# A change to a kernel

A Trainium2 kernel in raw Bass. Each change is traced through the code before it is run; then its result is given, and at the end why.

## The inputs

From the reference program:

~~~python
kernel_name = 'mk_gnn_preln_d4_gnn_r32_3f9e62'
~~~

The reference program's inputs, by name, type and shape:

~~~text
x: float32 [3125, 64]
src: int32 [53125]
dst: int32 [53125]
edge_attr_32: float32 [53125, 32]
edge_attr_64: float32 [53125, 64]
edge_weight: float32 [53125]
edge_weight_n2: float32 [53125]
L0_gnn_u: float32 [16, 1]
L0_gnn_W1: float32 [97, 128]
L0_gnn_b1: float32 [128]
L0_gnn_W2: float32 [128, 64]
L0_gnn_b2: float32 [64]
L1_gnn_W: float32 [64, 512]
L1_gnn_att_src: float32 [8, 64]
L1_gnn_att_dst: float32 [8, 64]
L1_gnn_bias: float32 [64]
L2_gnn_W1_msg: float32 [192, 64]
L2_gnn_b1_msg: float32 [64]
L2_gnn_W2_msg: float32 [64, 64]
L2_gnn_b2_msg: float32 [64]
L2_gnn_W1_upd: float32 [128, 64]
L2_gnn_b1_upd: float32 [64]
L2_gnn_W2_upd: float32 [64, 64]
L2_gnn_b2_upd: float32 [64]
L3_gnn_W: float32 [64, 64]
L3_gnn_b: float32 [64]
L3_gnn_deg_coeff: float32 [2]
L3_gnn_coeff_param: float32 [3]
L3_gnn_scale_param: float32 [1]
~~~

## The kernel

This version passes the check below. Parts that the changes do not touch are left out, as marked.

~~~python
import concourse.bass as bass
from concourse import mybir
from contextlib import ExitStack
F32 = mybir.dt.float32
BF16 = mybir.dt.bfloat16
I32 = mybir.dt.int32
ALU = mybir.AluOpType
ACT = mybir.ActivationFunctionType
AX = mybir.AxisListType
P = 128
N = 3125
E = 53125
NT = 25
NP = NT * P
M = N + E
J = 440
L = P * J
SORT_W = 512
SORT_L = P * SORT_W
CP = L // SORT_W
# ... lines 21 to 26 stand in the diff
H = 8
WIN = 16
NWIN = 196
ACC_W = 200
IB = 14
BODIES = 46
ITEMS = IB * BODIES
R0 = 36
RE = 66
# ... lines 36 to 38 left out
class Kern:
    pass
class Order:
    def __init__(self, name, sb, dram):
# ... lines 43 to 49 left out
        self.key = dram("key" + name, (SORT_L,), I32)
        self.ent = sb("ent" + name, [P, J], I32)
        self.other = sb("other" + name, [P, J], I32)
# ... lines 53 to 55 left out
def build(nc, a, out):
    top = ExitStack()
    with top:
        K = Kern()
        K.nc, K.a, K.out = nc, a, out
        K.semaphores = []
        def sb(n, s, d=F32):
            return top.enter_context(nc.sbuf_tensor(n, s, d))
        def dram(n, s, d=F32):
            return nc.dram_tensor(n, s, d, kind="Internal").ap()
        K.ident = sb("ident", [P, P])
        K.x = sb("x", [P, NT, D])
        K.hn = sb("hn", [P, NT, D])
        K.by_src = Order("s", sb, dram)
        K.by_dst = Order("d", sb, dram)
        K.meta = sb("meta", [P, J, 2], I32)
        K.st = sb("st", [P, D])
        K.nodes = sb("nodes", [P, J])
        K.keepc = sb("keepc", [CP, SORT_W])
        K.nxc = sb("nxc", [CP, 1])
        K.nmc = sb("nmc", [CP, 2])
        K.node0c = sb("node0c", [CP, 1], I32)
        K.nodec = sb("nodec", [CP, SORT_W])
        K.base = sb("base", [P, J])
        K.co = sb("co", [P, 5])
        K.co_parts = sb("co_parts", [P, 8])
        K.item_out = sb("item_out", [1, ITEMS], I32)
        K.body_w = sb("body_w", [1, BODIES], I32)
        K.item_slot = sb("item_slot", [1, ITEMS], I32)
        K.item_first = sb("item_first", [1, BODIES], I32)
        K.srct = sb("srct", [P, J], I32)
        K.cid = sb("cid", [P, SORT_W], I32)
        K.pcol = sb("pcol", [P, 1], I32)
        K.iot = sb("iot", [P, NP])
        K.lower = sb("lower", [NP // 64, NP // 64])
        K.sums0 = dram("sums0", (L, D))
        K.sums2 = dram("sums2", (L, D))
        K.sums3 = dram("sums3", (L, D))
        K.rowsd = dram("rowsd", (P, J, RE), I32)
        K.pairs = dram("pairs", (SORT_L,), I32)
        K.tab1 = dram("tab1", (NP, R1))
# ... lines 97 to 120 stand in the diff
        with nc.sbuf_tensor("wh", [P, NT, R3], F32) as K.wh:
            layer3_gather(K)
            layer3_finish(K)
def renew_semaphores(K):
    K.nc.clear_and_free_semaphores(K.semaphores)
    K.nc.all_engine_barrier()
    K.semaphores = []
class Step:
    def __init__(self, nc, pool_ahead=False, meet=True):
        self.nc, self.pool_ahead, self.meet = nc, pool_ahead, meet
# ... lines 131 to 149 left out
class Phase:
    def __init__(self, K, name):
        self.K, self.nc, self.name, self.st = K, K.nc, name, ExitStack()
# ... lines 153 to 157 left out
    def sb(self, n, s, d=F32):
        return self.st.enter_context(self.nc.sbuf_tensor(f"{self.name}_{n}", s, d))
    def ps(self, n, s=(P, 512), d=F32):
        return self.st.enter_context(self.nc.psum_tensor(f"{self.name}_{n}", list(s), d))
    def sem(self, n):
        s = self.nc.alloc_semaphore(name=f"{self.name}_{n}")
        self.K.semaphores.append(s)
# ... lines 165 to 287 stand in the diff
    with Phase(K, "set" + by.name) as ph:
        key = ph.sb("key", [P, J], I32)
        nxt = ph.sb("nxt", [P, 1], I32)
        nodei = ph.sb("nodei", [P, J], I32)
        lo_i = ph.sb("lo_i", [P, J], I32)
        node = ph.sb("node", [P, J])
        hi = ph.sb("hi", [P, J])
        lo = ph.sb("lo", [P, J])
        t0 = ph.sb("t0", [P, J])
        t1 = ph.sb("t1", [P, J])
# ... lines 298 to 301 left out
        cnt = ph.sb("cnt", [HI, LO])
        run = ph.sb("run", [HI, LO])
        start = ph.sb("start", [HI, LO])
        ones = ph.sb("ones", [HI, LO])
        base = ph.sb("base", [HI, 1])
        endf = ph.sb("endf", [P, NT])
# ... lines 308 to 314 stand in the diff
        keep, node0, fk, nm = by.keep, by.node0, by.fk, by.nm
        with Step(nc, pool_ahead=True) as block:
            @block.sync
            def _(sp):
                sp.dma_start(key[:, :], kd[0:L].rearrange("(p j) -> p j", p=P)).then_inc(loaded, 16)
                with nc.allow_non_contiguous_dma(reason="one value per partition"):
                    sp.dma_start(nxt[:, :], kd[J:J + L].rearrange("(p j) -> p j", p=P)[:, 0:1]).then_inc(loaded, 16)
                sp.wait_ge(d2, 1)
                sp.dma_start(by.endd.rearrange("(h l) -> h l", l=LO), run[:, :]).then_inc(stored, 16)
                sp.dma_start(by.startd.rearrange("(h l) -> h l", l=LO), start[:, :]).then_inc(stored, 16)
                sp.dma_start(by.cntd.rearrange("(h l) -> h l", l=LO), cnt[:, :]).then_inc(stored, 16)
# ... lines 326 to 328 left out
                with nc.allow_non_contiguous_dma(reason="one value per node, once"):
                    sp.dma_start(endf[:, :], ends).then_inc(lded, 16)
                    sp.dma_start(by.cnt[:, 0:NT - 1], counts[:, 0:NT - 1]).then_inc(lded, 16)
                    sp.dma_start(by.cnt[0:N - (NT - 1) * P, NT - 1:], counts[0:N - (NT - 1) * P, NT - 1:]).then_inc(lded, 16)
                sp.wait_ge(lded, 48)
            @block.vector
            def _(dve):
# ... lines 336 to 345 left out
                else:
                    v.tensor_scalar(ent[:, :], key[:, :], 0xFFFF, None, ALU.bitwise_and)
                    v.tensor_scalar(nxt[:, :], nxt[:, :], 0xFFFF, None, ALU.bitwise_and)
                    v.drain().then_inc(by.indexed, 1)
# ... lines 350 to 404 left out
            def _(pe):
                pe.wait_ge(dn, 1)
                nc.tensor.matmul(hist[0:HI, 0:LO], zero[:, 0:HI], zero[:, :], start=True, stop=False).then_inc(used, 2)
                with pe.Fori(0, NBLK // 2) as it:
                    for s in range(2):
                        pe.wait_ge(hot, it * 2 + s + 1)
                        for j in range(TB):
                            last = nc.tensor.matmul(hist[0:HI, 0:LO], one_hi[:, s, j, :], one_lo[:, s, j, :],
# ... lines 413 to 421 left out
class Ring:
    def __init__(self, ph, width, dt=F32, size=RING, rows=True):
        self.size = size
        self.rows = ph.sb("rows", [P, size, TB, width], dt) if rows else None
        self.idx = ph.sb("ring_idx", [P, size, TB], I32)
        self.indexed = ph.sem("indexed")
        self.gathered = [ph.sem(f"gathered{s}") for s in range(size)]
        self.begun = ph.sem("begun")
def block_cols(it, s, size=RING):
    return bass.ds((it * size + s) * TB, TB)
def gather_rounds(nc, pool, ring, table, idx, freed, taken=None):
    def body(it, first):
        for s in range(ring.size):
# ... lines 435 to 445 left out
            if not first:
                for sem, per in freed:
                    pool.wait_ge(sem[s], it * per)
            pool.sem_inc(ring.begun, 1)
            for j in range(TB):
                nc.gpsimd.indirect_dma_start(
                    out=ring.rows[:, s, j, :], out_offset=None, in_=table,
                    in_offset=bass.IndirectOffsetOnAxis(ap=ring.idx[:, s, j:j + 1], axis=0)
                ).then_inc(ring.gathered[s], 16)
# ... lines 455 to 467 left out
def layer0_pass(K):
    nc = K.nc
    half = D // 2
    with Phase(K, "l0g") as ph:
        rows = ph.sb("rows", [P, J, R0], I32)
        gathered = [ph.sem(f"gathered{b}") for b in range(NBLK)]
        begun = ph.sem("begun")
        list_setup(K, K.by_src)
        with Step(nc, pool_ahead=True) as block:
            @block.gpsimd
            def _(pool):
                pool.wait_ge(K.by_src.indexed, 1)
                pool.sem_inc(begun, 1)
                for j in range(J):
                    nc.gpsimd.indirect_dma_start(
# ... lines 483 to 490 stand in the diff
            kb = ph.sb("kb", [P, TB])
            mb = ph.sb("mb", [P, TB])
            nb = ph.sb("nb", [P, TB])
            scanned = [ph.sem(f"scanned{s}") for s in range(RING)]
            stored = [ph.sem(f"stored{s}") for s in range(RING)]
            out = K.sums0.rearrange("(p j) d -> p j d", p=P)
            with Step(nc, pool_ahead=True) as block:
                @block.sync
                def _(sp):
                    def body(it, first):
                        for s in range(RING):
                            sp.wait_ge(scanned[s], it + 1)
                            sp.dma_start(out[:, block_cols(it, s), :], sums[:, s]).then_inc(stored[s], 16)
                    rounds(sp, body)
                    for s in range(RING):
                        sp.wait_ge(stored[s], NBLK // RING * 16)
                @block.scalar
                def _(act):
                    for b in range(NBLK):
                        act.wait_ge(gathered[b], TB * 16)
                    nc.scalar.copy(K.by_src.other[:, :], rows[:, :, half + 2])
                    nc.scalar.copy(K.meta[:, :, :], rows[:, :, half:half + 2])
                @block.vector
                def _(dve):
# ... lines 515 to 517 left out
                    for b in range(NBLK):
                        s, js = b % RING, slice(b * TB, (b + 1) * TB)
                        r = rows[:, js, 0:half].bitcast(F32)
                        dve.wait_ge(gathered[b], TB * 16)
# ... lines 522 to 535 left out
def collect(K, by, table, nsum, res, pool_ahead=False):
    nc = K.nc
    with Phase(K, "col" + table.tensor.name) as ph:
        sel = ph.sb("sel", [P, NP])
# ... lines 540 to 550 left out
        ready, begun, made, pm, got = ph.sems("ready", "begun", "made", "pm", "got")
        nm, fk, end = by.nm, by.fk, by.end
        with Step(nc, pool_ahead) as block:
            @block.gpsimd
            def _(pool):
                pool.wait_ge(ready, 1)
                pool.sem_inc(begun, 1)
                for w in range(NT):
                    nc.gpsimd.indirect_dma_start(out=res[:, w, :], out_offset=None, in_=table,
                                                 in_offset=bass.IndirectOffsetOnAxis(ap=end[:, w:w + 1], axis=0)).then_inc(got, 16)
# ... lines 561 to 613 left out
def node_dense(K, name, feat, F, w1, hid, func, b1, w2, put, w1d=None, pool_ahead=False):
# ... lines 615 to 617 left out
    with Phase(K, name) as ph:
# ... lines 619 to 624 left out
        loaded, turned, moved, first, acted, second, used = ph.sems(
            "loaded", "turned", "moved", "first", "acted", "second", "used")
        two = w2 is not None
        nl = (w1 is not None) + 2 * two
        C = D if two else hid
        with Step(nc, pool_ahead) as block:
# ... lines 631 to 641 left out
            def _(pe):
                for t in range(n_groups + 2):
# ... lines 644 to 652 left out
                    if 1 <= t <= n_groups:
# ... lines 654 to 660 left out
                        else:
                            if u >= 2:
                                pe.wait_ge(used, u - 1)
                            for k in range(n):
                                last = nc.tensor.matmul(pc[u % 2][:, k * C:(k + 1) * C], ft[:, u % 2, k * P:(k + 1) * P], W1[:, :],
                                                        start=True, stop=True)
                            last.then_inc(second, 1)
                    if two and t >= 2:
# ... lines 669 to 672 left out
                        for k in range(groups[u][1]):
                            last = nc.tensor.matmul(pc[u % 2][:, k * C:(k + 1) * C], ht[:, u % 2, k * P:(k + 1) * P], W2[:, :],
# ... lines 675 to 695 left out
            def _(dve):
                for t, (w, n) in enumerate(groups):
                    dve.wait_ge(second, t + 1)
                    put(nc.vector, slice(w, w + n), pc[t % 2][:, 0:n * C].rearrange("p (w c) -> p w c", c=C)).then_inc(used, 1)
def normalise(K, name, pool_ahead=False):
# ... lines 701 to 730 left out
            def _(act):
                act.wait_ge(d1, 1)
                nc.scalar.sqrt(var[:, :], var[:, :]).then_inc(rooted, 1)
def layer0_finish(K):
    nc = K.nc
    with Phase(K, "l0f") as ph:
        res = ph.sb("res", [P, NT, D])
        feat = ph.sb("feat", [P, NT, 97])
        b2 = ph.sb("b2", [P, D])
        u0 = ph.sb("u0", [P, 1])
# ... lines 741 to 746 stand in the diff
            def _(sp):
                sp.dma_start(b2[:, :], K.a["L0_gnn_b2"].unsqueeze(0).to_broadcast([P, D])).then_inc(loaded, 16)
                sp.dma_start(u0[:, :], K.a["L0_gnn_u"][0:1, :].to_broadcast([P, 1])).then_inc(loaded, 16)
            @block.vector
            def _(dve):
                v = nc.vector
                dve.wait_ge(loaded, 32)
                wide = lambda t, n: t.unsqueeze(2).to_broadcast([P, NT, n])
                v.tensor_scalar(m[:, :, 0], K.by_src.cnt[:, :], 1.0, None, ALU.max)
                v.tensor_scalar(m[:, :, 1], K.by_src.cnt[:, :], 0.0, None, ALU.is_gt)
# ... lines 757 to 768 left out
    with Phase(K, "t1") as ph:
        W = ph.sb("W", [D, H, D])
        at = ph.sb("at", [D, 2, H, D])
# ... lines 772 to 774 left out
        loaded = ph.sem("loaded")
        with Step(nc, True) as block:
            @block.sync
            def _(sp):
                sp.dma_start(W[:, :, :], K.a["L1_gnn_W"].rearrange("k (h c) -> k h c", h=H)).then_inc(loaded, 16)
                for i, n in enumerate(("L1_gnn_att_src", "L1_gnn_att_dst")):
                    sp.dma_start(at[:, i], K.a[n].unsqueeze(0).to_broadcast([D, H, D])).then_inc(loaded, 16)
            @block.vector
            def _(dve):
# ... lines 784 to 791 left out
                for i in range(2):
                    v.tensor_reduce(V[:, i * H:(i + 1) * H], pr[:, i], AX.X, ALU.add)
        def put(v, w, ps):
            return v.tensor_copy(tab[:, w, D + 1:D + 17], ps)
        node_dense(K, "t1m", K.hn, D, None, 2 * H, None, None, None, put, w1d=V, pool_ahead=True)
        store_table(K, K.tab1, tab)
def store_table(K, table, tab, pool_ahead=False):
    nc = K.nc
    with Phase(K, "st" + table.tensor.name) as ph:
        stored = ph.sem("stored")
        with Step(nc, pool_ahead) as block:
            @block.sync
# ... lines 804 to 839 stand in the diff
    nc = K.nc
    with Phase(K, "s2t") as ph:
        keyc = ph.sb("keyc", [CP, SORT_W], I32)
        nodei = ph.sb("nodei", [CP, SORT_W], I32)
        srci = ph.sb("srci", [CP, SORT_W], I32)
        srcf = ph.sb("srcf", [CP, SORT_W])
        nxt = ph.sb("nxt", [CP, 1], I32)
        same = ph.sb("same", [CP, 1])
        turn = ph.ps("turn")
        loaded, ready, turned = ph.sems("loaded", "ready", "turned")
        with Step(nc, True) as block:
            @block.sync
            def _(sp):
                sp.dma_start(keyc[:, :], K.pairs[0:L].rearrange("(p j) -> p j", p=CP)).then_inc(loaded, 16)
                with nc.allow_non_contiguous_dma(reason="one value per partition"):
                    sp.dma_start(nxt[:, :], K.pairs[SORT_W:SORT_W + L].rearrange("(p j) -> p j", p=CP)[:, 0:1]).then_inc(loaded, 16)
            @block.vector
            def _(dve):
# ... lines 858 to 866 left out
                v.drain().then_inc(ready, 1)
# ... lines 868 to 874 left out
                dve.wait_ge(turned, 1)
# ... lines 876 to 878 left out
            def _(pe):
                pe.wait_ge(ready, 1)
                for g in range(4):
                    last = nc.tensor.transpose(turn[:, g * P:g * P + CP], srcf[:, g * P:(g + 1) * P], K.ident[0:CP, 0:CP])
                last.then_inc(turned, 1)
def layer1_gather(K):
    nc = K.nc
    with Phase(K, "l1g") as ph:
        ring = Ring(ph, R1)
        kept = [ph.sem(f"kept{s}") for s in range(RING)]
        stored = [ph.sem(f"stored{s}") for s in range(RING)]
        with Step(nc, True, meet=False) as block:
            @block.gpsimd
            def _(pool):
                gather_rounds(nc, pool, ring, K.tab1, K.srct, [(kept, 1), (stored, 16)])
            @block.scalar
            def _(act):
                def body(it, first):
                    for s in range(RING):
                        act.wait_ge(ring.gathered[s], (it + 1) * TB * 16)
                        act.dma_start(K.g1[:, block_cols(it, s), :], ring.rows[:, s, :, 0:D + 1]).then_inc(stored[s], 16)
                        nc.scalar.copy(K.atp[:, block_cols(it, s), :], ring.rows[:, s, :, D + 1:D + 17]).then_inc(kept[s], 1)
# ... lines 901 to 915 stand in the diff
            @block.vector
            def _(dve):
                dve.wait_ge(loaded, 16)
                nc.vector.tensor_scalar(K.by_dst.ent[:, :], key[:, :], 0xFFFF, None, ALU.bitwise_and)
                nc.vector.drain().then_inc(K.by_dst.indexed, 1)
def layer1_softmax(K):
    nc = K.nc
    W = SORT_W
    with Phase(K, "l1s") as ph:
        A = ph.sb("A", [CP, 2 * H, W])
        F = K.F
        first = ph.sb("first", [P, R1])
# ... lines 928 to 932 left out
        last = ph.sb("last", [CP, H])
# ... lines 934 to 938 left out
        turned, moved, got, made, crossed, ready, expd, begin, begun = ph.sems(
            "turned", "moved", "got", "made", "crossed", "ready", "expd", "begin", "begun")
        with Step(nc, True) as block:
            @block.gpsimd
            def _(pool):
                pool.wait_ge(begin, 1)
                pool.sem_inc(begun, 1)
                nc.gpsimd.indirect_dma_start(out=first[0:CP, :], out_offset=None, in_=K.tab1,
                                             in_offset=bass.IndirectOffsetOnAxis(ap=K.node0c[:, 0:1], axis=0)).then_inc(got, 16)
# ... lines 948 to 966 left out
            def _(act):
                for r in range(2 * H):
                    act.wait_ge(turned, r + 1)
                    nc.scalar.copy(A[:, r, :], bank[r % 4][0:CP, :]).then_inc(moved, 1)
                for h in range(H):
                    act.wait_ge(ready, h + 1)
                    nc.scalar.activation(F[:, h, :], F[:, h, :], ACT.Exp).then_inc(expd, 1)
# ... lines 974 to 1038 left out
def layer1_items(K):
    nc = K.nc
    HI = ITEMS // 2
# ... lines 1042 to 1050 left out
        first = ph.sb("first", [1, BODIES])
# ... lines 1052 to 1057 left out
        far, loaded, compared, counted, selected, spread = ph.sems(
            "far", "loaded", "compared", "counted", "selected", "spread")
        with Step(nc, True) as block:
            @block.sync
            def _(sp):
                st = K.by_dst.startd.rearrange("(w s) -> w s", s=WIN)
                sp.wait_ge(far, 1)
                with nc.allow_non_contiguous_dma(reason="one value per window"):
                    sp.dma_start(wst[:, 0:1], st[1:1 + P, 0:1]).then_inc(loaded, 16)
                    sp.dma_start(wst[0:NWIN - 1 - P, 1:2], st[1 + P:NWIN, 0:1]).then_inc(loaded, 16)
# ... lines 1068 to 1140 left out
def layer1_spread(K):
    nc = K.nc
    HI = ITEMS // 2
# ... lines 1144 to 1148 left out
            def _(dve):
                for i in range(4):
                    nc.vector.memset(K.acc[:, i * ACC_W // 4:(i + 1) * ACC_W // 4, :], 0.0)
# ... lines 1152 to 1162 left out
            def _(act):
                for n in range(2 * H):
                    h, i = n // 2, n % 2
                    act.wait_ge(spread, n + 1)
                    nc.scalar.copy(K.item_ex[:, h, i * HI:(i + 1) * HI], bank[n % 4][:, 0:HI]).then_inc(kept, 1)
def layer1_sums(K):
    nc = K.nc
    with Phase(K, "l1a") as ph:
# ... lines 1171 to 1177 left out
        SPAN = 7 * (D + 1)
# ... lines 1179 to 1246 left out
        W = ph.sb("W", [D, H * D])
        nrm = ph.sb("nrm", [P, 2, H, D])
        at = ph.sb("at", [D, 2, H, 8, WIN])
        pt = [[ph.ps(f"pt{i}{j}") for j in range(2)] for i in range(2)]
        po = [ph.ps(f"po{i}") for i in range(2)]
        loaded, scaled, turned, moved, times, added = ph.sems("loaded", "scaled", "turned", "moved", "times", "added")
        with Step(nc, True) as block:
            @block.sync
            def _(sp):
                sp.dma_start(bias[:, :], K.a["L1_gnn_bias"].unsqueeze(0).to_broadcast([P, D])).then_inc(loaded, 16)
                sp.dma_start(W[:, :], K.a["L1_gnn_W"]).then_inc(loaded, 16)
                sp.wait_ge(loaded, 32)
# ... lines 1259 to 1311 left out
        W = ph.sb("W", [D, R2])
        tab = ph.sb("tab", [P, NT, R2])
        b1 = ph.sb("b1", [P, R2])
        loaded = ph.sem("loaded")
        with Step(nc, True) as block:
            @block.sync
            def _(sp):
                sp.dma_start(W[:, :].rearrange("k (i d) -> k i d", i=2),
                             K.a["L2_gnn_W1_msg"][D:3 * D, :].rearrange("(i k) d -> k i d", i=2)).then_inc(loaded, 16)
                sp.dma_start(b1[:, 0:D], K.a["L2_gnn_b1_msg"].unsqueeze(0).to_broadcast([P, D])).then_inc(loaded, 16)
                sp.wait_ge(loaded, 32)
            @block.vector
            def _(dve):
                nc.vector.memset(b1[:, D:], 0.0)
# ... lines 1326 to 1333 left out
        loaded, d1, d2, a1, a2 = ph.sems("loaded", "d1", "d2", "a1", "a2")
        with Step(nc, meet=False) as block:
            @block.sync
            def _(sp):
                row = lambda n, k: K.a[n].unsqueeze(0).to_broadcast([P, k])
                sp.dma_start(co[:, 0:3], row("L3_gnn_coeff_param", 3)).then_inc(loaded, 16)
                sp.dma_start(co[:, 4:6], row("L3_gnn_deg_coeff", 2)).then_inc(loaded, 16)
                sp.dma_start(co[:, 6:7], row("L3_gnn_scale_param", 1)).then_inc(loaded, 16)
                sp.wait_ge(loaded, 48)
# ... lines 1343 to 1385 left out
def layer2_gather(K):
    nc = K.nc
    GRP = 4
    G = TB // GRP
# ... lines 1390 to 1392 left out
        ring = Ring(ph, R2)
        u = ph.sb("u", [P, RING, TB, RE], I32)
        wm = ph.sb("wm", [D, D])
        at = ph.sb("at", [D, 2, GRP * P])
# ... lines 1397 to 1399 left out
        loaded, turned, moved, times, projected = ph.sems("loaded", "turned", "moved", "times", "projected")
        sums = ph.sb("sums", [P, RING, TB, D])
        first = ph.sb("first", [P, R2])
# ... lines 1403 to 1406 left out
        fetched, mixed, acted, scanned, freed, stored = (
            [ph.sem(f"{n}{s}") for s in range(RING)] for n in ("fetched", "mixed", "acted", "scanned", "freed", "stored"))
# ... lines 1409 to 1412 left out
            def _(pool):
                nc.gpsimd.indirect_dma_start(out=first[:, :], out_offset=None, in_=K.tab2,
                                             in_offset=bass.IndirectOffsetOnAxis(ap=K.by_dst.node0[:, 0:1], axis=0)).then_inc(got, 16)
                gather_rounds(nc, pool, ring, K.tab2, None, [(freed, 1)], taken=(fetched, u))
# ... lines 1417 to 1523 left out
        loaded = ph.sem("loaded")
# ... lines 1525 to 1527 left out
            def _(sp):
                for t, n in ((b2m, "L2_gnn_b2_msg"), (b2u, "L2_gnn_b2_upd")):
                    sp.dma_start(t[:, :], K.a[n].unsqueeze(0).to_broadcast([P, D])).then_inc(loaded, 16)
                sp.dma_start(W2m[:, :], K.a["L2_gnn_W2_msg"]).then_inc(loaded, 16)
                sp.wait_ge(loaded, 48)
# ... lines 1533 to 1560 left out
        W = ph.sb("W", [D, D])
        sq = ph.sb("sq", [P, NT, D])
        loaded, d1, a3 = ph.sems("loaded", "d1", "a3")
        with Step(nc) as block:
            @block.sync
            def _(sp):
                sp.dma_start(b[:, :], K.a["L3_gnn_b"].unsqueeze(0).to_broadcast([P, D])).then_inc(loaded, 16)
                sp.dma_start(W[:, :], K.a["L3_gnn_W"]).then_inc(loaded, 16)
                sp.wait_ge(loaded, 32)
# ... lines 1570 to 1574 left out
            def _(dve):
                v = nc.vector
                v.tensor_tensor(sq[:, :, :], wh[:, :, 0:D], wh[:, :, 0:D], ALU.mult)
                v.memset(wh[:, :, C1:], 0.0)
                v.drain()
                v.tensor_reduce(wh[:, :, D], sq[:, :, :], AX.X, ALU.add)
                v.drain().then_inc(d1, 1)
            @block.scalar
            def _(act):
                act.wait_ge(d1, 1)
                nc.scalar.sqrt(wh[:, :, D], wh[:, :, D]).then_inc(a3, 1)
                act.wait_ge(a3, 1)
        store_table(K, K.tab3, wh)
    with Phase(K, "l3g") as ph:
        ring = Ring(ph, R3)
# ... lines 1590 to 1592 left out
        first = ph.sb("first", [P, R3])
# ... lines 1594 to 1598 left out
        neg = ph.sb("neg", [P, TB])
        bb = ph.sb("bb", [P, TB])
        got = ph.sem("got")
        scanned, freed, stored = ([ph.sem(f"{n}{s}") for s in range(RING)] for n in ("scanned", "freed", "stored"))
# ... lines 1603 to 1605 left out
            def _(pool):
                nc.gpsimd.indirect_dma_start(out=first[:, :], out_offset=None, in_=K.tab3,
                                             in_offset=bass.IndirectOffsetOnAxis(ap=K.by_src.node0[:, 0:1], axis=0)).then_inc(got, 16)
                gather_rounds(nc, pool, ring, K.tab3, K.by_src.other, [(freed, 1)])
# ... lines 1610 to 1671 left out
        done, stored = ph.sems("done", "stored")
# ... lines 1673 to 1686 left out
            def _(sp):
                sp.wait_ge(done, 1)
                sp.dma_start(K.out[0:(NT - 1) * P, :].rearrange("(w p) d -> p w d", p=P), K.x[:, 0:NT - 1, :]).then_inc(stored, 16)
                sp.dma_start(K.out[(NT - 1) * P:N, :], K.x[0:N - (NT - 1) * P, NT - 1, :]).then_inc(stored, 16)
                sp.wait_ge(stored, 32)
# ... lines 1692 to 1722 left out
~~~

## The check

Each version is built for the chip and then run in the instruction-level simulator with its race detector on. The run must end, and the outputs must be finite and agree with the reference within bounds. A version can fail by a data race, a semaphore race, a deadlock, NaN or inf, wrong values, a read of memory that it has not written, or a refusal by the build. The simulator fills memory that was never written with NaN and refuses most reads of bytes that still belong to an earlier tile.

## Change 1, to the kernel above

~~~diff
--- before.py
+++ after.py
@@ -21,6 +21,7 @@
 TB = 44
 NBLK = J // TB
 RING = 2
+EDGES_FIRST = 6
 BIG = 3.4028235e38
 KEY_ONE = 1 << 28
 D = 64
@@ -97,24 +98,23 @@
         K.tab2 = dram("tab2", (NP, R2))
         K.tab3 = dram("tab3", (NP, R3))
         K.g1 = dram("g1", (P, J, D + 1))
-        sort_keys(K, "s", K.a["nodess"], K.by_src.key, first=True)
-        layer0_pass(K)
-        layer0_finish(K)
+        sort_sources(K)
         with Phase(K, "ep") as ph:
-            ring = Ring(ph, RE, I32)
-            with nc.sbuf_tensor("F", [CP, H, SORT_W], F32) as K.F, \
-                    nc.sbuf_tensor("item_rel", [P, ITEMS], F32) as K.item_rel, \
-                    nc.sbuf_tensor("sel", [P, 4, ITEMS], F32) as K.sel:
-                with nc.sbuf_tensor("atp", [P, J, 2 * H], F32) as K.atp:
-                    layer1_gather(K)
-                    layer1_softmax(K)
-                edge_gathers(K, ph, ring)
-                with nc.sbuf_tensor("acc", [P, ACC_W, D + 1], F32) as K.acc:
-                    with nc.sbuf_tensor("item_ex", [P, H, ITEMS], F32) as K.item_ex:
-                        layer1_spread(K)
-                        layer1_sums(K)
-                    layer1_finish(K)
-            layer2_tables(K)
+            K.edges = EdgeRows(ph)
+            layer0_pass(K)
+            layer0_finish(K)
+        with nc.sbuf_tensor("F", [CP, H, SORT_W], F32) as K.F, \
+                nc.sbuf_tensor("item_rel", [P, ITEMS], F32) as K.item_rel, \
+                nc.sbuf_tensor("sel", [P, 4, ITEMS], F32) as K.sel:
+            with nc.sbuf_tensor("atp", [P, J, 2 * H], F32) as K.atp:
+                layer1_gather(K)
+                layer1_softmax(K)
+            with nc.sbuf_tensor("acc", [P, ACC_W, D + 1], F32) as K.acc:
+                with nc.sbuf_tensor("item_ex", [P, H, ITEMS], F32) as K.item_ex:
+                    layer1_spread(K)
+                    layer1_sums(K)
+                layer1_finish(K)
+        layer2_tables(K)
         renew_semaphores(K)
         layer2_gather(K)
         layer2_finish(K)
@@ -165,123 +165,177 @@
         return s
     def sems(self, *names):
         return [self.sem(n) for n in names]
-def sort_keys(K, name, nodes, key, first=False, pairs=False, alone=False):
+def sort_signs(v, K, bits, sgn, flip, neg):
+    for b in range(7):
+        v.tensor_scalar(bits[:, b:b + 1], K.pcol[:, :], b, 1, ALU.logical_shift_right, ALU.bitwise_and)
+    v.drain()
+    v.tensor_scalar(sgn[:, 0:7], bits[:, 0:7], -2.0, 1.0, ALU.mult, ALU.add)
+    v.memset(sgn[:, 7:8], 1.0)
+    v.drain()
+    v.tensor_tensor(flip[:, 0:7], sgn[:, 1:8], sgn[:, 0:7], ALU.mult)
+    v.tensor_scalar(neg[:, :], sgn[:, 0:1], -1.0, None, ALU.mult)
+    v.drain()
+def sort_turns():
+    return [k for k in range(10, 17) for b in (k - 1, 8)]
+def sort_network(v, dve, X, sgn, flip, neg, ready, swapped):
+    n = X[0].shape[1] // SORT_W
+    cur, spare = X
+    turn = 0
+    for k in range(1, 17):
+        v.drain()
+        if k <= 8:
+            half = 2 ** (k - 1)
+            w = cur[:, :].rearrange("p (a x) -> p a x", x=4 * half)
+            part = w[:, :, 2 * half:] if k == 1 else w[:, :, half:3 * half]
+            v.tensor_scalar(part, part, -1.0, None, ALU.mult)
+        elif k == 9:
+            w = cur[:, :].rearrange("p (n x) -> p n x", n=n)
+            v.tensor_scalar(w[:, :, 0:256], w[:, :, 0:256], sgn[:, 0:1], None, ALU.mult)
+            v.tensor_scalar(w[:, :, 256:512], w[:, :, 256:512], neg[:, 0:1], None, ALU.mult)
+        else:
+            v.tensor_scalar(cur[:, :], cur[:, :], flip[:, k - 10:k - 9], None, ALU.mult)
+        for b in range(k - 1, -1, -1):
+            if k >= 10 and b in (k - 1, 8):
+                v.drain().then_inc(ready, 1)
+                turn += 1
+                dve.wait_ge(swapped, turn)
+                cur, spare = spare, cur
+            else:
+                v.drain()
+            d = 2 ** (b - 9) if b >= 9 else 2 ** b
+            s = cur[:, :].rearrange("p (a two d) -> p a two d", two=2, d=d)
+            t = spare[:, :].rearrange("p (a two d) -> p a two d", two=2, d=d)
+            v.tensor_tensor(t[:, :, 0, :], s[:, :, 0, :], s[:, :, 1, :], ALU.min)
+            v.tensor_tensor(t[:, :, 1, :], s[:, :, 0, :], s[:, :, 1, :], ALU.max)
+            cur, spare = spare, cur
+    v.drain()
+    return cur
+def turn_buffers(X):
+    side = 0
+    for k in range(1, 17):
+        for b in range(k - 1, -1, -1):
+            if k >= 10 and b in (k - 1, 8):
+                yield X[side], X[1 - side]
+                side = 1 - side
+            side = 1 - side
+def turn_blocks(nc, pe, X, turn_ps, ident, ready, turned):
+    n = X[0].shape[1] // SORT_W
+    for m, (c, t) in enumerate(turn_buffers(X)):
+        pe.wait_ge(ready, m + 1)
+        for h in range(n):
+            for g in range(4):
+                at = h * SORT_W + g * P
+                last = nc.tensor.transpose(turn_ps[m % 2][h][:, g * P:(g + 1) * P], c[:, at:at + P], ident)
+        last.then_inc(turned, 1)
+def keep_turned(nc, act, X, turn_ps, turned, swapped):
+    n = X[0].shape[1] // SORT_W
+    for m, (c, t) in enumerate(turn_buffers(X)):
+        act.wait_ge(turned, m + 1)
+        for h in range(n):
+            last = nc.scalar.copy(t[:, h * SORT_W:(h + 1) * SORT_W], turn_ps[m % 2][h][:, :])
+        last.then_inc(swapped, 1)
+def sort_sources(K):
     nc = K.nc
     W = SORT_W
-    with Phase(K, "sort" + name) as ph:
+    with Phase(K, "sorts") as ph:
         raw = ph.sb("raw", [P, W], I32)
-        other = ph.sb("other", [P, 2, W], I32) if pairs else None
         X = [ph.sb("x0", [P, W]), ph.sb("x1", [P, W])]
         bits = ph.sb("bits", [P, 8], I32)
         sgn = ph.sb("sgn", [P, 8])
         flip = ph.sb("flip", [P, 8])
         neg = ph.sb("neg", [P, 1])
-        turn_ps = [ph.ps(f"turn{i}") for i in range(2)]
-        loaded, consts, cleared, step, turned, swapped, done_, stored = ph.sems(
-            "loaded", "consts", "cleared", "step", "turned", "swapped", "done", "stored")
-        swaps = []
-        with Step(nc, pool_ahead=not first) as block:
+        turn_ps = [[ph.ps(f"turn{i}")] for i in range(2)]
+        loaded, consts, cleared, ready, turned, swapped, done_, stored = ph.sems(
+            "loaded", "consts", "cleared", "ready", "turned", "swapped", "done", "stored")
+        with Step(nc) as block:
             @block.gpsimd
             def _(pool):
-                if first:
-                    nc.gpsimd.iota(K.cid[:, :], [[1, W]], base=KEY_ONE, channel_multiplier=W)
-                    nc.gpsimd.memset(K.x[:, NT - 1, :], 0.0).then_inc(cleared, 1)
-                    nc.gpsimd.memset(K.ident[:, :], 0.0).then_inc(cleared, 1)
-                    pool.wait_ge(cleared, 2)
-                    nc.gpsimd.affine_select(out=K.ident[:, :], in_=K.ident[:, :], compare_op=ALU.not_equal, fill=1.0,
-                                            base=0, pattern=[[-1, P]], channel_multiplier=1)
-                    nc.gpsimd.iota(K.pcol[:, :], [[1, 1]], base=0, channel_multiplier=1).then_inc(consts, 1)
-                    nc.gpsimd.iota(K.iot[:, :], [[1, NP]], base=0, channel_multiplier=0, allow_small_or_imprecise_dtypes=True)
-                    nc.gpsimd.memset(K.lower[:, :], 0.0).then_inc(cleared, 1)
-                    pool.wait_ge(cleared, 3)
-                    nc.gpsimd.affine_select(out=K.lower[:, :], in_=K.lower[:, :], compare_op=ALU.is_ge, fill=1.0,
-                                            base=0, pattern=[[-1, NP // 64]], channel_multiplier=1)
-            @block.vector
-            def _(dve):
-                n = 0
-                def did(ins):
-                    nonlocal n
-                    n += 1
-                    ins.then_inc(step, 1)
-                def settle():
-                    dve.wait_ge(step, n)
-                if first:
-                    dve.wait_ge(consts, 1)
-                dve.wait_ge(loaded, 48 if pairs else 16)
-                for b in range(7):
-                    did(nc.vector.tensor_scalar(bits[:, b:b + 1], K.pcol[:, :], b, 1, ALU.logical_shift_right, ALU.bitwise_and))
-                did(nc.vector.tensor_scalar(raw[:, :], raw[:, :], 13 if pairs else 16, None, ALU.logical_shift_left))
-                settle()
-                did(nc.vector.tensor_scalar(sgn[:, 0:7], bits[:, 0:7], -2.0, 1.0, ALU.mult, ALU.add))
-                did(nc.vector.memset(sgn[:, 7:8], 1.0))
-                if pairs:
-                    did(nc.vector.tensor_tensor(other[:, 0, :], other[:, 0, :], other[:, 1, :], ALU.bitwise_or))
-                    settle()
-                low = other[:, 0, :] if pairs else K.cid[:, :]
-                did(nc.vector.tensor_tensor(X[0][:, :].bitcast(I32), raw[:, :], low, ALU.bitwise_or))
-                settle()
-                did(nc.vector.tensor_tensor(flip[:, 0:7], sgn[:, 1:8], sgn[:, 0:7], ALU.mult))
-                did(nc.vector.tensor_scalar(neg[:, :], sgn[:, 0:1], -1.0, None, ALU.mult))
-                settle()
-                cur, spare = X
-                for k in range(1, 17):
-                    if k <= 8:
-                        half = 2 ** (k - 1)
-                        v = cur[:, :].rearrange("p (a x) -> p a x", x=4 * half)
-                        part = v[:, :, 2 * half:] if k == 1 else v[:, :, half:3 * half]
-                        did(nc.vector.tensor_scalar(part, part, -1.0, None, ALU.mult))
-                    elif k == 9:
-                        did(nc.vector.tensor_scalar(cur[:, 0:256], cur[:, 0:256], sgn[:, 0:1], None, ALU.mult))
-                        did(nc.vector.tensor_scalar(cur[:, 256:512], cur[:, 256:512], neg[:, 0:1], None, ALU.mult))
-                    else:
-                        did(nc.vector.tensor_scalar(cur[:, :], cur[:, :], flip[:, k - 10:k - 9], None, ALU.mult))
-                    settle()
-                    for b in range(k - 1, -1, -1):
-                        if k >= 10 and b in (k - 1, 8):
-                            swaps.append((cur, spare, n))
-                            if alone:
-                                dve.wait_ge(turned, len(swaps))
-                                did(nc.vector.tensor_copy(spare[:, :], turn_ps[(len(swaps) - 1) % 2][:, :]))
-                                settle()
-                            else:
-                                dve.wait_ge(swapped, len(swaps))
-                            cur, spare = spare, cur
-                        d = 2 ** (b - 9) if b >= 9 else 2 ** b
-                        s = cur[:, :].rearrange("p (a two d) -> p a two d", two=2, d=d)
-                        t = spare[:, :].rearrange("p (a two d) -> p a two d", two=2, d=d)
-                        did(nc.vector.tensor_tensor(t[:, :, 0, :], s[:, :, 0, :], s[:, :, 1, :], ALU.min))
-                        did(nc.vector.tensor_tensor(t[:, :, 1, :], s[:, :, 0, :], s[:, :, 1, :], ALU.max))
-                        settle()
-                        cur, spare = spare, cur
-                nc.vector.tensor_scalar(raw[:, :], cur[:, :].bitcast(I32), KEY_ONE - 1, None,
-                                        ALU.bitwise_and).then_inc(done_, 1)
+                nc.gpsimd.iota(K.cid[:, :], [[1, W]], base=KEY_ONE, channel_multiplier=W)
+                nc.gpsimd.iota(K.pcol[:, :], [[1, 1]], base=0, channel_multiplier=1).then_inc(consts, 1)
+                nc.gpsimd.memset(K.x[:, NT - 1, :], 0.0).then_inc(cleared, 1)
+                nc.gpsimd.memset(K.ident[:, :], 0.0).then_inc(cleared, 1)
+                pool.wait_ge(cleared, 2)
+                nc.gpsimd.affine_select(out=K.ident[:, :], in_=K.ident[:, :], compare_op=ALU.not_equal, fill=1.0,
+                                        base=0, pattern=[[-1, P]], channel_multiplier=1).then_inc(consts, 1)
+                nc.gpsimd.iota(K.iot[:, :], [[1, NP]], base=0, channel_multiplier=0, allow_small_or_imprecise_dtypes=True)
+                nc.gpsimd.memset(K.lower[:, :], 0.0).then_inc(cleared, 1)
+                pool.wait_ge(cleared, 3)
+                nc.gpsimd.affine_select(out=K.lower[:, :], in_=K.lower[:, :], compare_op=ALU.is_ge, fill=1.0,
+                                        base=0, pattern=[[-1, NP // 64]], channel_multiplier=1)
+            @block.vector
+            def _(dve):
+                v = nc.vector
+                dve.wait_ge(consts, 1)
+                sort_signs(v, K, bits, sgn, flip, neg)
+                dve.wait_ge(loaded, 16)
+                v.tensor_scalar(raw[:, :], raw[:, :], 16, None, ALU.logical_shift_left)
+                v.drain()
+                v.tensor_tensor(X[0][:, :].bitcast(I32), raw[:, :], K.cid[:, :], ALU.bitwise_or)
+                v.drain()
+                cur = sort_network(v, dve, X, sgn, flip, neg, ready, swapped)
+                v.tensor_scalar(raw[:, :], cur[:, :].bitcast(I32), KEY_ONE - 1, None, ALU.bitwise_and).then_inc(done_, 1)
             @block.tensor
             def _(pe):
-                if first:
-                    pe.wait_ge(consts, 1)
-                for m, (c, t, at) in enumerate(swaps):
-                    pe.wait_ge(step, at)
-                    for g in range(4):
-                        last = nc.tensor.transpose(turn_ps[m % 2][:, g * P:(g + 1) * P], c[:, g * P:(g + 1) * P], K.ident[:, :])
-                    last.then_inc(turned, 1)
+                pe.wait_ge(consts, 2)
+                turn_blocks(nc, pe, X, turn_ps, K.ident[:, :], ready, turned)
             @block.scalar
             def _(act):
-                for m, (c, t, at) in enumerate(() if alone else swaps):
-                    act.wait_ge(turned, m + 1)
-                    nc.scalar.copy(t[:, :], turn_ps[m % 2][:, :]).then_inc(swapped, 1)
-            @block.sync
-            def _(sp):
-                sp.dma_start(raw[:, :], nodes.rearrange("(p f) -> p f", p=P)).then_inc(loaded, 16)
-                if pairs:
-                    sp.dma_start(other[:, 0, :], K.a["srcs"].rearrange("(p f) -> p f", p=P)).then_inc(loaded, 16)
-                    sp.dma_start(other[:, 1, :], K.a["edge_bits"].rearrange("(p f) -> p f", p=P)).then_inc(loaded, 16)
-                if first:
-                    sp.dma_start(K.x[:, 0:NT - 1, :], K.a["x"][0:(NT - 1) * P, :].rearrange("(w p) d -> p w d", p=P)).then_inc(stored, 16)
-                    sp.wait_ge(cleared, 2)
-                    sp.dma_start(K.x[0:N - (NT - 1) * P, NT - 1, :], K.a["x"][(NT - 1) * P:N, :]).then_inc(stored, 16)
+                keep_turned(nc, act, X, turn_ps, turned, swapped)
+            @block.sync
+            def _(sp):
+                sp.dma_start(raw[:, :], K.a["nodess"].rearrange("(p f) -> p f", p=P)).then_inc(loaded, 16)
+                sp.dma_start(K.x[:, 0:NT - 1, :], K.a["x"][0:(NT - 1) * P, :].rearrange("(w p) d -> p w d", p=P)).then_inc(stored, 16)
+                sp.wait_ge(cleared, 2)
+                sp.dma_start(K.x[0:N - (NT - 1) * P, NT - 1, :], K.a["x"][(NT - 1) * P:N, :]).then_inc(stored, 16)
                 sp.wait_ge(done_, 1)
-                sp.dma_start(key.rearrange("(p f) -> p f", p=P), raw[:, :]).then_inc(stored, 16)
-                sp.wait_ge(stored, 48 if first else 16)
+                sp.dma_start(K.by_src.key.rearrange("(p f) -> p f", p=P), raw[:, :]).then_inc(stored, 16)
+                sp.wait_ge(stored, 48)
+def sort_destinations(K):
+    nc = K.nc
+    W = SORT_W
+    with Phase(K, "sortd") as ph:
+        raw = ph.sb("raw", [P, W], I32)
+        node = ph.sb("node", [P, 2, W], I32)
+        other = ph.sb("other", [P, 2, W], I32)
+        X = [ph.sb("x0", [P, 2 * W]), ph.sb("x1", [P, 2 * W])]
+        bits = ph.sb("bits", [P, 8], I32)
+        sgn = ph.sb("sgn", [P, 8])
+        flip = ph.sb("flip", [P, 8])
+        neg = ph.sb("neg", [P, 1])
+        turn_ps = [[ph.ps(f"turn{i}{h}") for h in range(2)] for i in range(2)]
+        loaded, ready, turned, swapped, done_, stored = ph.sems(
+            "loaded", "ready", "turned", "swapped", "done", "stored")
+        with Step(nc, pool_ahead=True) as block:
+            @block.vector
+            def _(dve):
+                v = nc.vector
+                sort_signs(v, K, bits, sgn, flip, neg)
+                dve.wait_ge(loaded, 48)
+                v.tensor_scalar(node[:, 0, :], raw[:, :], 13, None, ALU.logical_shift_left)
+                v.tensor_scalar(node[:, 1, :], raw[:, :], 16, None, ALU.logical_shift_left)
+                v.tensor_tensor(other[:, 0, :], other[:, 0, :], other[:, 1, :], ALU.bitwise_or)
+                v.drain()
+                v.tensor_tensor(X[0][:, 0:W].bitcast(I32), node[:, 0, :], other[:, 0, :], ALU.bitwise_or)
+                v.tensor_tensor(X[0][:, W:].bitcast(I32), node[:, 1, :], K.cid[:, :], ALU.bitwise_or)
+                v.drain()
+                cur = sort_network(v, dve, X, sgn, flip, neg, ready, swapped)
+                v.tensor_scalar(node[:, :, :].rearrange("p t w -> p (t w)"), cur[:, :].bitcast(I32), KEY_ONE - 1, None,
+                                ALU.bitwise_and).then_inc(done_, 1)
+            @block.tensor
+            def _(pe):
+                turn_blocks(nc, pe, X, turn_ps, K.ident[:, :], ready, turned)
+            @block.scalar
+            def _(act):
+                keep_turned(nc, act, X, turn_ps, turned, swapped)
+            @block.sync
+            def _(sp):
+                sp.dma_start(raw[:, :], K.a["nodesd"].rearrange("(p f) -> p f", p=P)).then_inc(loaded, 16)
+                sp.dma_start(other[:, 0, :], K.a["srcs"].rearrange("(p f) -> p f", p=P)).then_inc(loaded, 16)
+                sp.dma_start(other[:, 1, :], K.a["edge_bits"].rearrange("(p f) -> p f", p=P)).then_inc(loaded, 16)
+                sp.wait_ge(done_, 1)
+                sp.dma_start(K.pairs.rearrange("(p f) -> p f", p=P), node[:, 0, :]).then_inc(stored, 16)
+                sp.dma_start(K.by_dst.key.rearrange("(p f) -> p f", p=P), node[:, 1, :]).then_inc(stored, 16)
+                sp.wait_ge(stored, 32)
 def list_setup(K, by):
     nc = K.nc
     HI, LO = 50, 64
@@ -308,7 +362,7 @@
         hist = ph.ps("hist")
         basep = ph.ps("basep")
         loaded, hot, used, dn, d2, p2, stored, lded = ph.sems("loaded", "hot", "used", "dn", "d2", "p2", "stored", "lded")
-        by.indexed = ph.sem("indexed")
+        by.indexed = ph.sem("indexed") if by is K.by_src else K.by_dst_indexed
         ent = by.ent
         pairs = by is K.by_dst
         kd = K.pairs if pairs else by.key
@@ -483,8 +537,10 @@
                         out=rows[:, j, :], out_offset=None, in_=K.a["rec_s"],
                         in_offset=bass.IndirectOffsetOnAxis(ap=K.by_src.ent[:, j:j + 1], axis=0)
                     ).then_inc(gathered[j // TB], 16)
-        sort_keys(K, "p", K.a["nodesd"], K.pairs, pairs=True)
+                K.edges.gather(nc, pool, range(0, EDGES_FIRST))
+        sort_destinations(K)
         list_setup(K, K.by_dst)
+        edge_order(K)
         src_to_tiles(K)
         with Phase(K, "l0s") as ph:
             sums = ph.sb("sums", [P, RING, TB, D])
@@ -741,6 +797,10 @@
         m = ph.sb("m", [P, NT, 2])
         loaded = ph.sem("loaded")
         collect(K, K.by_src, K.sums0, D // 2, res, True)
+        with Step(nc, meet=False) as block:
+            @block.gpsimd
+            def _(pool):
+                K.edges.gather(nc, pool, range(EDGES_FIRST, NBLK))
         half = D // 2
         with Step(nc, True) as block:
             @block.sync
@@ -804,36 +864,32 @@
             def _(sp):
                 sp.dma_start(table.rearrange("(w p) r -> p w r", p=P), tab[:, :, :]).then_inc(stored, 16)
                 sp.wait_ge(stored, 16)
-def edge_gathers(K, ph, ring):
-    nc = K.nc
-    stored = [ph.sem(f"stored{s}") for s in range(RING)]
-    with Step(nc, meet=False) as block:
-        @block.gpsimd
-        def _(pool):
-            def store(it, s):
-                pool.wait_ge(ring.gathered[s], (it + 1) * TB * 16)
-                nc.gpsimd.dma_start(K.rowsd[:, block_cols(it, s), :], ring.rows[:, s]).then_inc(stored[s], 16)
-            def gather(it, s, first):
-                nc.gpsimd.tensor_copy(ring.idx[:, s, :], K.by_dst.ent[:, block_cols(it, s)]).then_inc(ring.indexed, 1)
-                pool.wait_ge(ring.indexed, it * RING + s + 1)
-                if not first:
-                    pool.wait_ge(stored[s], it * 16)
-                pool.sem_inc(ring.begun, 1)
-                for j in range(TB):
-                    nc.gpsimd.indirect_dma_start(
-                        out=ring.rows[:, s, j, :], out_offset=None, in_=K.a["rec_d"],
-                        in_offset=bass.IndirectOffsetOnAxis(ap=ring.idx[:, s, j:j + 1], axis=0)
-                    ).then_inc(ring.gathered[s], 16)
-            pool.wait_ge(K.by_dst.indexed, 1)
-            gather(0, 0, True)
-            gather(0, 1, True)
-            store(0, 0)
-            with pool.Fori(1, NBLK // RING) as it:
-                gather(it, 0, False)
-                store(it - 1, 1)
-                gather(it, 1, False)
-                store(it, 0)
-            store(NBLK // RING - 1, 1)
+class EdgeRows:
+    def __init__(self, ph):
+        ph.K.by_dst_indexed = ph.sem("by_dst_indexed")
+        self.K, self.ring = ph.K, Ring(ph, RE, I32)
+        self.stored = [ph.sem(f"stored{s}") for s in range(RING)]
+    def gather(self, nc, pool, blocks):
+        K, ring, stored = self.K, self.ring, self.stored
+        def store(b):
+            s = b % RING
+            pool.wait_ge(ring.gathered[s], (b // RING + 1) * TB * 16)
+            nc.gpsimd.dma_start(K.rowsd[:, b * TB:(b + 1) * TB, :], ring.rows[:, s]).then_inc(stored[s], 16)
+        pool.wait_ge(K.by_dst_indexed, 1)
+        for b in blocks:
+            s = b % RING
+            if b >= RING:
+                pool.wait_ge(stored[s], b // RING * 16)
+            pool.sem_inc(ring.begun, 1)
+            for j in range(TB):
+                nc.gpsimd.indirect_dma_start(
+                    out=ring.rows[:, s, j, :], out_offset=None, in_=K.a["rec_d"],
+                    in_offset=bass.IndirectOffsetOnAxis(ap=K.by_dst.ent[:, b * TB + j:b * TB + j + 1], axis=0)
+                ).then_inc(ring.gathered[s], 16)
+            if b > blocks[0]:
+                store(b - 1)
+        store(blocks[-1])
+        if blocks[-1] == NBLK - 1:
             for s in range(RING):
                 pool.wait_ge(stored[s], NBLK // RING * 16)
 def src_to_tiles(K):
@@ -901,15 +957,13 @@
                 rounds(act, body)
                 for s in range(RING):
                     act.wait_ge(stored[s], NBLK // RING * 16)
-        sort_keys(K, "e", K.a["nodesd"], K.by_dst.key, alone=True)
-        edge_order(K)
         layer1_items(K)
 def edge_order(K):
     nc = K.nc
     with Phase(K, "eo") as ph:
         key = ph.sb("key", [P, J], I32)
         loaded = ph.sem("loaded")
-        with Step(nc, True, meet=False) as block:
+        with Step(nc, True) as block:
             @block.sync
             def _(sp):
                 sp.dma_start(key[:, :], K.by_dst.key[0:L].rearrange("(p j) -> p j", p=P)).then_inc(loaded, 16)
~~~

### Trace

1. Hunks in order.
 - Constants: `EDGES_FIRST = 6` is added.
 - `build`: `sort_sources` replaces the first sort. Phase "ep" now wraps only `layer0_pass` and `layer0_finish`. Layer 1 and `layer2_tables` move outside it, and `edge_gathers` goes.
 - Sorts: `sort_keys` splits into helpers, `sort_sources` (one 512-wide half, 2 PSUM banks) and `sort_destinations` (two halves in `X` [P, 1024], 4 banks, `raw`/`node`/`other`). Drains replace `step` counts.
 - `list_setup`: `by.indexed` for by_dst becomes `K.by_dst_indexed`.
 - `layer0_pass`: the pool appends edge blocks 0..5, and `sort_destinations` and `edge_order` run here.
 - `layer0_finish`: an added `meet=False` step gathers blocks 6..9.
 - `EdgeRows`: ring of 2 slots, `stored` semaphores, unrolled.
 - `layer1_gather`: the third sort and `edge_order` leave. `edge_order` now meets.

2. Is the network still a sort on two halves? At k<=8 the sign period is `4 * half`, at most 512, so it never straddles a half. k=9 views `(n x)` with n=2, x=512 and signs 0:256 and 256:512 of each. Turned stages use d = 2**(b-9), at most 64. k=16 uses `flip[:, 6]` = sgn[7]*sgn[6] with sgn[7]=1, which restores the plain sign. The pairing `(a two d)` divides 1024 at d=256. The values match the old network applied to each half.

3. Do PE, ACT and DVE agree on the buffers? `turn_buffers` yields `X[side], X[1-side]`, flips once for a turn and once per stage. `sort_network` swaps `cur, spare` at the same points. Before k=10 there are 45 swaps, so cur is X[1] in both. k=10,b=9 turns X[1] into X[0], the compare writes X[1]; b=8 turns X[1] into X[0] again. Fourteen turns, so `ready` and `swapped` both end at 14.

4. Are the turns ordered? DVE runs `v.drain().then_inc(ready, 1)`, PE waits `m + 1` and reads c, its last transpose raises `turned`, ACT waits and writes t, DVE waits `swapped`. In a middle trip DVE then overwrites the buffer PE read, and PE has finished because ACT waited on it. PE reaches bank pair m%2 again only after `swapped` passed both m and m+1. No bank is shared by two engines at once.

5. In the wide sort ACT issues two copies and only the second carries `then_inc(swapped, 1)`. Does it vouch for the first? The Trainium skill's page on the tensor engine gives ScalarE as a strict FIFO, and its PSUM page says engine-attached updates fire on completion. Unlike the sequencer nop that the PSUM page warns of, the increment rides on an engine copy behind the first. That is the thinnest ordering here, but the queue order supports it.

6. Same-engine order on DVE: multiply, drain, min and max, drain. Min and max write different columns of t and only read s. In `sort_signs`, bits, then sgn with the column 7 memset, then flip and neg are each split by a drain. The passing code also relies on `v.drain()` between dependent vector instructions, as in `sq` and then `tensor_reduce`.

7. Constants in `sort_sources`: DVE reads `K.cid` after `consts` 1, raised by the pcol iota behind the cid iota. Each core finishes its share of one pool instruction before the next, and completion needs all eight cores, so cid is written. PE waits 2, which only the ident `affine_select` can supply after pcol. `K.ident` is selected only after `cleared` 2. `sort_destinations` reads cid, pcol and ident after the full `Step(nc)`.

8. `sort_destinations` data: `loaded` 48 covers three loads; `node[:, 0]` is shifted by 13 and `node[:, 1]` by 16, as the two old sorts did. `K.pairs` and `by_dst.key` are stored, and `stored` 32 is awaited before `list_setup` and `edge_order` read them. Operands are legal: at most three dims beyond partitions.

9. Can the pool's early wait deadlock? Its queue runs 440 source gathers, then `pool.wait_ge(K.by_dst_indexed, 1)`. The increment is in `edge_order`, after `sort_destinations` and `list_setup(by_dst)`. Both steps print `pool_ahead=True`; `sort_destinations` has no gpsimd block, and the printed part of `list_setup` has none. Parts of `list_setup` and `Step` are left out, so nothing more can be said. The source gathers stand before this wait, so `gathered[b]` in l0s is also reachable.

10. Is the semaphore one object? `EdgeRows.__init__` allocates it before `layer0_pass`; `list_setup` assigns it to `by.indexed`; `edge_order` increments `K.by_dst.indexed`. The visible increment in `list_setup` stands in the `else` beside the 0xFFFF mask of `key`. Were the hidden branch to increment too, the gathers could start early on `ent`.

11. Ring by hand. b=0 gathers slot 0. b=1 gathers slot 1, stores 0 after gathered[0] reaches 704. b=2 waits stored[0]>=16, already issued. b=5 waits stored[1]>=32 (blocks 1 and 3), gathers, stores 4; then store(5). Second call: b=6 waits stored[0]>=48 (0, 2, 4); b=7 waits stored[1]>=48 (1, 3, 5), then store(6); b=9 waits 64; store(8), store(9), final wait 80 = 5*16. Every wait has its issue before it, and each slot has one store in flight.

12. Who writes `by_dst.ent` under the gathers? They now read it directly, not a copy in `ring.idx`. `edge_order` is its last visible writer, and the drain carries the increment.

13. Is the ring freed too early when "ep" closes? The gather step is `meet=False`, so other engines run on. `tab1` must be stored before `layer1_gather`, and `build` offers only `layer0_finish` for that; `store_table(K, K.tab1, tab)` takes `pool_ahead=False`, so the pool joins there, after its wait for 80. That closes both the reuse and the store of `rowsd`.

14. Waits lost with the third sort: its end also joined ACT after the l1g loop. Now `layer1_items` follows under `Step(nc, True)`, whose end meets ACT before `layer1_softmax` reads `K.atp`. It nests inside l1g, so the ring is not reused meanwhile.

15. Space: l0g rows 63360 bytes, ring 23232 and the wide sort about 18 KiB stand together, over persistent tensors of very roughly 60 KiB. That is well under the 208 KiB usable. The sort holds four banks of eight.

16. Weighing: no fault follows from the printed lines. The riskiest new access is the pool reading `by_dst.ent` and filling the ring during layer 0. `pool.wait_ge(K.by_dst_indexed, 1)` closes its start and the wait for 80 before the tab1 store closes its end. Remaining doubt lies in the pool's part in the left-out lines of `list_setup`, and in the two-copy increment on ACT. A pass is expected.

Verdict before the run: it passes the check (chance of passing: 77 in 100).

### Result

The version passed the check. It also gave the right result on a Trainium2 chip.

## Why change 1 passed

A near version failed with a data race:

~~~text
RaceCondition: Single-core race (core 0)
READ(sorts_x1) without proper synchronization with prior op WRITE(sorts_x1) which is DVE instruction #15, but this READ is only synchronized with DVE instructions through #14.
Prior Instruction I-85 : DVE TensorTensor out=[dt.float32@sorts_x1_set:[[512, 128], [2, 256]]] in=[dt.float32@sorts_x0_set:[[512, 128], [2, 256]], dt.float32@sorts_x0_set+1:[[512, 128], [2, 256]]] op=AluOpType.min 
[cut]
~~~

From that version to this one:

~~~diff
--- before.py
+++ after.py
@@ -183,4 +183,5 @@
     turn = 0
     for k in range(1, 17):
+        v.drain()
         if k <= 8:
             half = 2 ** (k - 1)
@@ -963,5 +964,5 @@
         key = ph.sb("key", [P, J], I32)
         loaded = ph.sem("loaded")
-        with Step(nc, True, meet=False) as block:
+        with Step(nc, True) as block:
             @block.sync
             def _(sp):
~~~

The place most easily broken is the join between two rounds in `sort_network`. Each round ends with the b=0 `min` and `max` writing `spare`, which then becomes `cur`. The next round's multiply reads and rewrites that buffer in place. Drains inside the b loop stand before each compare, so without the added `v.drain()` at the head of the k loop nothing separates the last compare from the next multiply.

The near version lacked that line. It also had `meet=False` in `edge_order`, which never touches `sorts_x1`, so that difference does not bear on this message. Its message names an unsynchronised READ of `sorts_x1` after DVE #15, a `min` from `sorts_x0` with pattern `[2, 256]`, covered only through #14. Stride 2 is d=1. Counting DVE instructions in `sort_sources` without drains gives 7 for bits, 2 for sgn, 2 for flip and neg, 2 for the key, then the k=1 multiply as #14 and its `min` as #15. The message is cut before it names the reader, but in the near version the only read of that buffer before the next drain is the k=2 multiply. The drain before the compare covers #14, which fits.

The message reports the race, and the Trainium skill's VectorE page gives the rule: the automatic pipeline flush is no data-visibility fence for a same-engine read after a write. In this code the explicit `v.drain()` supplies the order. The message concerns the narrow sort; the same line serves the wide one, whose separate failure was not run.

The trace in hindsight. Step 6 decided the tested risk: "multiply, drain, min and max, drain" is the order the added line gives, but it did not single out the join between rounds, and step 16 named the pool's reads as riskiest instead. Recounted: 45 swaps before k=10, 14 turns, gathered 704, stored waits 16 to 64 and 80 at the end, 63360 and 23232 bytes all hold. Steps 9, 13 and 14 rested on the left-out body of `Step` and on left-out lines of `list_setup`, step 10 on a guess about a hidden branch, and step 13 also on where the tab1 phase is called. The pass settles for the checker that these orders hold, and the two-copy increment of step 5; the chip's right result is separate evidence.

To carry over. When per-instruction semaphore waits on VectorE are replaced by drains in nested loops, check the join between outer trips: the last write of one round and the first in-place read of the next need a covering wait or an explicit drain between them.
